# Fast attention path: output products, head turns and attention turns split into half-size pieces on a new schedule

A Trainium2 kernel in raw Bass, reviewed for correctness before it was run.

## The reference

~~~python
import numpy as np
import jax
import jax.numpy as jnp
def _softmax(x, axis=-1):
    return jax.nn.softmax(x, axis=axis)
def _gelu(x):
    return jax.nn.gelu(x, approximate=True)
def _silu(x):
    return jax.nn.silu(x)
def _sigmoid(x):
    return jax.nn.sigmoid(x)
def _layernorm(x, axis=-1, eps=1e-05):
    m = jnp.mean(x, axis=axis, keepdims=True)
    v = jnp.var(x, axis=axis, keepdims=True)
    return (x - m) / jnp.sqrt(v + eps)
def _scatter_add(tgt, idx, src, axis=0):
    return tgt.at[idx].add(src)
def _segment_sum(src, seg, n):
    return jax.ops.segment_sum(src, seg, n)
kernel_name = 'mk_prb_d1_jaxref_r8_c1e1c4'
def setup_inputs(seed: int=0):
    np.random.seed(seed)
    _w = jnp.asarray
    def _L0_attn_setup():
        import jax, jax.numpy as jnp
        import numpy as np
        D_MODEL = 128
        N_HEADS = 16
        HEAD_DIM = D_MODEL // N_HEADS
        D_LATENT = 32
        LAMBDA_DECAY = 0.01
        TIME_STEP = 0.01
        CLAMP = 10000.0
        def _reference_tuple_inner(x, Wq, Wk, Wv, Wo, W_down_kv, W_up_k, W_up_v):
            B, S, _ = x.shape
            q = x @ Wq
            k = x @ Wk
            v = x @ Wv
            latent_kv = (k + v) @ W_down_kv
            k_rec = latent_kv @ W_up_k
            v_rec = latent_kv @ W_up_v
            def heads(t):
                return t.reshape(B, S, N_HEADS, HEAD_DIM).transpose(0, 2, 1, 3)
            qh, kh, vh = (heads(q), heads(k_rec), heads(v_rec))
            scale = 1.0 / (jnp.sqrt(jnp.float32(D_MODEL)) + 1e-08)
            scores = jnp.einsum('bhqd,bhkd->bhqk', qh, kh) * scale
            scores = jnp.clip(jnp.nan_to_num(scores, nan=-1000000000.0), -CLAMP, CLAMP)
            idx = jnp.arange(S, dtype=jnp.float32)
            decay = jnp.exp(-LAMBDA_DECAY * TIME_STEP * jnp.abs(idx[:, None] - idx[None, :]))
            scores = scores * decay[None, None, :, :]
            scores = jnp.clip(jnp.nan_to_num(scores, nan=-1000000000.0), -CLAMP, CLAMP)
            attn = jax.nn.softmax(scores, axis=-1)
            out = jnp.einsum('bhqk,bhkd->bhqd', attn, vh)
            out = out.transpose(0, 2, 1, 3).reshape(B, S, D_MODEL)
            return (out @ Wo, latent_kv)
        key = jax.random.key(seed)
        ks = jax.random.split(key, 8)
        B, S = (2, 256)
        def w(k, i, o):
            return jax.random.normal(k, (i, o), dtype=jnp.float32) * 0.02
        return {'x': jax.random.normal(ks[0], (B, S, D_MODEL), dtype=jnp.float32), 'Wq': w(ks[1], D_MODEL, D_MODEL), 'Wk': w(ks[2], D_MODEL, D_MODEL), 'Wv': w(ks[3], D_MODEL, D_MODEL), 'Wo': w(ks[4], D_MODEL, D_MODEL), 'W_down_kv': w(ks[5], D_MODEL, D_LATENT), 'W_up_k': w(ks[6], D_LATENT, D_MODEL), 'W_up_v': w(ks[7], D_LATENT, D_MODEL)}
    _L0_attn_in = _L0_attn_setup()
    def _L0_ffn_setup():
        import jax, jax.numpy as jnp
        import numpy as np
        E = 8
        TOP_K = 2
        H = 128
        F = 512
        LN_EPS = 1e-12
        key = jax.random.key(seed)
        ks = jax.random.split(key, 9)
        s = lambda k, shape, scale: jax.random.normal(k, shape, dtype=jnp.float32) * scale
        return {'hidden_states': s(ks[0], (4, 256, H), 1.0), 'Wr': s(ks[1], (E, H), 0.02), 'br': jnp.zeros((E,), jnp.float32), 'W1': s(ks[2], (E, F, H), 0.02), 'b1': jnp.zeros((E, F), jnp.float32), 'W2': s(ks[3], (E, H, F), 0.02), 'b2': jnp.zeros((E, H), jnp.float32), 'ln_w': jnp.ones((H,), jnp.float32), 'ln_b': jnp.zeros((H,), jnp.float32)}
    _L0_ffn_in = _L0_ffn_setup()
    _d = {'L0_attn_x': _L0_attn_in['x'], 'L0_attn_Wq': _L0_attn_in['Wq'], 'L0_attn_Wk': _L0_attn_in['Wk'], 'L0_attn_Wv': _L0_attn_in['Wv'], 'L0_attn_Wo': _L0_attn_in['Wo'], 'L0_attn_W_down_kv': _L0_attn_in['W_down_kv'], 'L0_attn_W_up_k': _L0_attn_in['W_up_k'], 'L0_attn_W_up_v': _L0_attn_in['W_up_v'], 'L0_ffn_Wr': _L0_ffn_in['Wr'], 'L0_ffn_br': _L0_ffn_in['br'], 'L0_ffn_W1': _L0_ffn_in['W1'], 'L0_ffn_b1': _L0_ffn_in['b1'], 'L0_ffn_W2': _L0_ffn_in['W2'], 'L0_ffn_b2': _L0_ffn_in['b2'], 'L0_ffn_ln_w': _L0_ffn_in['ln_w'], 'L0_ffn_ln_b': _L0_ffn_in['ln_b']}
    _x0 = _d['L0_attn_x']
    _d['L0_attn_x'] = jax.random.normal(jax.random.fold_in(jax.random.key(seed), 1), (4, 512, 128), dtype=_x0.dtype)
    del _x0
    return _d
def reference(L0_attn_x, L0_attn_Wq, L0_attn_Wk, L0_attn_Wv, L0_attn_Wo, L0_attn_W_down_kv, L0_attn_W_up_k, L0_attn_W_up_v, L0_ffn_Wr, L0_ffn_br, L0_ffn_W1, L0_ffn_b1, L0_ffn_W2, L0_ffn_b2, L0_ffn_ln_w, L0_ffn_ln_b):
    def _L0_attn_ref(x, Wq, Wk, Wv, Wo, W_down_kv, W_up_k, W_up_v):
        import jax, jax.numpy as jnp
        import numpy as np
        D_MODEL = 128
        N_HEADS = 16
        HEAD_DIM = D_MODEL // N_HEADS
        D_LATENT = 32
        LAMBDA_DECAY = 0.01
        TIME_STEP = 0.01
        CLAMP = 10000.0
        def _reference_tuple_inner(x, Wq, Wk, Wv, Wo, W_down_kv, W_up_k, W_up_v):
            B, S, _ = x.shape
            q = x @ Wq
            k = x @ Wk
            v = x @ Wv
            latent_kv = (k + v) @ W_down_kv
            k_rec = latent_kv @ W_up_k
            v_rec = latent_kv @ W_up_v
            def heads(t):
                return t.reshape(B, S, N_HEADS, HEAD_DIM).transpose(0, 2, 1, 3)
            qh, kh, vh = (heads(q), heads(k_rec), heads(v_rec))
            scale = 1.0 / (jnp.sqrt(jnp.float32(D_MODEL)) + 1e-08)
            scores = jnp.einsum('bhqd,bhkd->bhqk', qh, kh) * scale
            scores = jnp.clip(jnp.nan_to_num(scores, nan=-1000000000.0), -CLAMP, CLAMP)
            idx = jnp.arange(S, dtype=jnp.float32)
            decay = jnp.exp(-LAMBDA_DECAY * TIME_STEP * jnp.abs(idx[:, None] - idx[None, :]))
            scores = scores * decay[None, None, :, :]
            scores = jnp.clip(jnp.nan_to_num(scores, nan=-1000000000.0), -CLAMP, CLAMP)
            attn = jax.nn.softmax(scores, axis=-1)
            out = jnp.einsum('bhqk,bhkd->bhqd', attn, vh)
            out = out.transpose(0, 2, 1, 3).reshape(B, S, D_MODEL)
            return (out @ Wo, latent_kv)
        return _reference_tuple_inner(x, Wq, Wk, Wv, Wo, W_down_kv, W_up_k, W_up_v)[0]
    def _L0_ffn_ref(hidden_states, Wr, br, W1, b1, W2, b2, ln_w, ln_b):
        import jax, jax.numpy as jnp
        import numpy as np
        E = 8
        TOP_K = 2
        H = 128
        F = 512
        LN_EPS = 1e-12
        bsz, seqlen, h = hidden_states.shape
        x = hidden_states.reshape(-1, h)
        logits = x @ Wr.T + br
        topk_vals, topk_idx = jax.lax.top_k(logits, TOP_K)
        topk_w = jax.nn.softmax(topk_vals, axis=-1)
        out = jnp.zeros_like(x)
        for e in range(E):
            cw = jnp.sum(topk_w * (topk_idx == e), axis=-1)
            y = jax.nn.gelu(x @ W1[e].T + b1[e], approximate=False) @ W2[e].T + b2[e]
            out = out + cw[:, None] * y
        z = out + x
        mu = jnp.mean(z, axis=-1, keepdims=True)
        var = jnp.mean(jnp.square(z - mu), axis=-1, keepdims=True)
        z = (z - mu) * jax.lax.rsqrt(var + LN_EPS) * ln_w + ln_b
        return z.reshape(bsz, seqlen, h)
    x = L0_attn_x
    xn = _layernorm(x, axis=-1)
    x = x + _L0_attn_ref(xn, L0_attn_Wq, L0_attn_Wk, L0_attn_Wv, L0_attn_Wo, L0_attn_W_down_kv, L0_attn_W_up_k, L0_attn_W_up_v) + _L0_ffn_ref(xn, L0_ffn_Wr, L0_ffn_br, L0_ffn_W1, L0_ffn_b1, L0_ffn_W2, L0_ffn_b2, L0_ffn_ln_w, L0_ffn_ln_b)
    return x
_drawn_inputs = setup_inputs
def setup_inputs(seed=0):
    import zlib
    import numpy as np
    out = dict(_drawn_inputs(seed))
    spreads = {'L0_ffn_br': (0.0, 0.1),
     'L0_ffn_b1': (0.0, 0.8),
     'L0_ffn_b2': (0.0, 0.511),
     'L0_ffn_ln_w': (1.0, 0.2),
     'L0_ffn_ln_b': (0.0, 0.323)}
    factors = {'L0_attn_Wq': 8.0,
     'L0_attn_Wk': 8.0,
     'L0_attn_Wv': 8.0,
     'L0_attn_Wo': 8.0,
     'L0_attn_W_down_kv': 8.0,
     'L0_attn_W_up_k': 8.0,
     'L0_attn_W_up_v': 8.0,
     'L0_ffn_W1': 2.927,
     'L0_ffn_W2': 2.674}
    for name, (base, spread) in spreads.items():
        noise = np.random.default_rng([zlib.crc32(name.encode()), seed]).standard_normal(out[name].shape)
        drawn = base * np.exp(spread * noise) if base else spread * noise
        out[name] = jnp.asarray(drawn.astype(out[name].dtype))
    for name, factor in factors.items():
        out[name] = (out[name] * factor).astype(out[name].dtype)
    return out
~~~

## The kernel before

This version passed the check below.

Parts that the change does not touch are left out, as marked.

~~~python
import concourse.bass as bass
from concourse import mybir
from contextlib import ExitStack
fp32 = mybir.dt.float32
bf16 = mybir.dt.bfloat16
i32 = mybir.dt.int32
ALU = mybir.AluOpType
ACT = mybir.ActivationFunctionType
AX = mybir.AxisListType
P = 128
B, S, D = 4, 512, 128
HEADS, HD = 16, 8
LATENT = 32
EXPERTS, F = 8, 512
QT = S // P
TILES = B * QT
PAIRS = B * HEADS
FC = F // P
CLAMP = 10000.0
SCALE = 1.0 / (float(D) ** 0.5 + 1e-8)
SLOTS = 2
SAFE = 64.0
GROUP = 4
GROUPS = PAIRS // GROUP
UNITS = 2 * PAIRS
DUOS = UNITS // 2
DUO_SLOTS = 4
SCORE_SLOTS = 3
OUT_BANK, TURN_BANK = 6, 7
OUTPUTS_AFTER, HEADS_AFTER, TURN_AFTER, NORMAL_AFTER = 4, 11, 13, 15
PARTS = 3
PRODUCTS = [(0, 0), (0, 1), (1, 0), (0, 2), (2, 0), (1, 1)]
ROW_STEP = 8
HEAD_ROWS = HD * ROW_STEP
COUPLES = HEADS // 2
RIGHT, LEFT, KEYS = 0, 1, 2
STACKED = len(PRODUCTS) * 16
SPLIT_STEPS = 10
TOP = 2
WORK = (TOP * TILES * P + EXPERTS * (P - 1)) // P
Y_PAIRS = (WORK + 1) // 2
PANEL = 2 * F + D + FC
VW = HD + 1
VL = D + EXPERTS
VL_TILES = 3
VL_BANKS = -(-TILES // VL_TILES)
ROUTED = (2 * VL_TILES, TILES)
X_SLOTS = 4
ROUNDER = 1.5 * 2.0 ** 30
HALF_TILE = (P - 1) / 2
HOT = 8
HOT_WIDE = P * HOT + WORK * TOP * TILES
UNIT = 2 * S
NORM_ROWS = 32
CHAIN = dict(identity=(0, D), wk=(D, 2 * D), wv=(2 * D, 3 * D), w_down=(3 * D, 3 * D + LATENT))
CHAIN_WIDE = 3 * D + LATENT
REST = {}
REST_WIDE = 0
# ... lines 59 to 63 left out
def build(nc, x_tiles, chain, w_up, w_router, rest, hot, weights, decay, fold, mend, out):
    with ExitStack() as ctx:
        def sb(name, shape, dt=fp32):
            return ctx.enter_context(nc.sbuf_tensor(name, shape, dt))
        def sem(name):
            return ctx.enter_context(nc.semaphore(name))
# ... lines 70 to 82 left out
        shared = sb("shared", [P, 8192])
        probs_fast = shared[:].rearrange("p (q c h n) -> p q c h n", q=DUO_SLOTS, c=2, h=2)
        x_rows = shared[:, 0:X_SLOTS * D].rearrange("p (a d) -> p a d", d=D)
        norm_test = shared[:, UNIT:UNIT + S]
# ... lines 87 to 124 left out
        kT_sb = sb("kT_sb", [D, TILES * P])
        v_sb = sb("v_sb", [P, TILES, HEADS, VW])
        attn = qT_sb[:].rearrange("p (t h d) -> p t h d", t=TILES, h=HEADS)
        fold_sb = sb("fold_sb", [P, 3, S])
# ... lines 129 to 143 left out
        starts_b = hot_b[:, P * HOT:HOT_WIDE].rearrange("p (j n) -> p j n", n=TOP * TILES)
        inv_fast = sb("inv_fast", [P, QT, GROUP, 1])
        stacked = sb("stacked", [P, 2, 3, COUPLES, S], bf16)
        stacked_words = stacked[:].rearrange("p b a j s -> p b (a j s)").bitcast(fp32)
# ... lines 148 to 166 left out
        ps = ctx.enter_context(nc.psum_tensor("ps", [P, 8, 512], fp32))
        q_scr = nc.dram_tensor("q_scr", (PAIRS, HD, S), fp32, kind="Internal").ap()
        k_scr = nc.dram_tensor("k_scr", (PAIRS, HD, S), fp32, kind="Internal").ap()
        xn_scr = nc.dram_tensor("xn_scr", (P * TILES, D), fp32, kind="Internal").ap()
        y_scr = nc.dram_tensor("y_scr", (P * WORK, D), fp32, kind="Internal").ap()
# ... lines 172 to 189 left out
        sel_ready, prefix_psum, rows_ready, tiles_hot, lanes_hot, source_psum, source_ready = (
            sem(n) for n in ("sel_ready", "prefix_psum", "rows_ready", "tiles_hot", "lanes_hot", "source_psum", "source_ready"))
        scores_ready, scores_read, max_ready, probs_ready = (
            sem(n) for n in ("scores_ready", "scores_read", "max_ready", "probs_ready"))
        probsT_psum, probsT_ready, attn_psum, attn_read = (
            sem(n) for n in ("probsT_psum", "probsT_ready", "attn_psum", "attn_read"))
        x_tile_in = [sem(f"x_tile_in{u}") for u in range(X_SLOTS)]
        y_out = [sem(f"y_out{u}") for u in range(2)]
        y_back = [sem(f"y_back{b}") for b in range(B)]
        xT_psum, xT_read, panel_ready, hT_psum, hidden_ready, y_psum, y_read = (
            sem(n) for n in ("xT_psum", "xT_read", "panel_ready", "hT_psum", "hidden_ready", "y_psum", "y_read"))
        combine_step, acc_ready = sem("combine_step"), sem("acc_ready")
        squares_ready, norms_psum, norms_read, checks_ready, checks_psum, flag_ready = (
            sem(n) for n in ("squares_ready", "norms_psum", "norms_read", "checks_ready", "checks_psum", "flag_ready"))
        parts_ready = [sem(f"{name}_parts_ready") for name in ("right", "left", "keys")]
        left_step = sem("left_step")
        rows_in = [[sem(f"{name}_rows_in{u}") for u in range(2)] for name in ("right", "left", "keys")]
        pool_step = sem("pool_step")
        fast_scores, fast_fixed, fast_probs, fast_used, fast_heads, fast_outT, fast_done, fast_step, out_clear = (
            sem(n) for n in ("fast_scores", "fast_fixed", "fast_probs", "fast_used", "fast_heads",
                             "fast_outT", "fast_done", "fast_step", "out_clear"))
        attnT_psum, attnT_ready, wo_psum, z_var, z_root, z_scaled, xb_step, rest_step, rest_ready, out_ready = (
            sem(n) for n in ("attnT_psum", "attnT_ready", "wo_psum", "z_var", "z_root", "z_scaled",
                             "xb_step", "rest_step", "rest_ready", "out_ready"))
        root_step = sem("root_step")
        STATS_AT = (62, 72, 86, 102)
        PROJECT_GROUPS = (9, 11, 13)
        PROJECT_AT = [TURN_AFTER + 2 * GROUP * group + 4 for group in PROJECT_GROUPS]
        LAST_TURN, LAST_ATTENTION, LAST_PROJECTION = (TURN_BANK, 0), (1, 2), (3, 4)
        HALF = S // 2
        MULTIPLY_AT = [n + 2 for n in PROJECT_AT]
        def score_bank(n):
            return 2 * ((n + 1) % SCORE_SLOTS)
        def batch_at(n, units, step=0):
            return units.index(n - step) if n - step in units else None
        def head_rows(ap, b):
            return ap[:, b * S:(b + 1) * S]
        def half_tiles(half):
            return slice(half * TILES // 2, (half + 1) * TILES // 2)
        def unit(n):
            duo, couple = divmod(n, 2)
            return duo // QT, duo % QT, couple
        def folding(tile):
            return RIGHT if tile < QT // 2 else LEFT
        def vl_place(t):
            return t // VL_TILES, t % VL_TILES * VL
        NORMS_AT, VERDICT_AT, CHECK_AT, FLAG_AT = 3, 6, 8, 10
        LEFT_AT = (10, 17, 24, 31)
        LEFT_STEPS = (0, 1, 3, 4, 6)
        FIRST_SPLIT_AT = 4
        Y_BANKS = (6, 7)
        block = ctx.enter_context(nc.Block())
        @block.gpsimd
        def _(pool):
            nc.gpsimd.memset(shift[0:1, 0:1], 1.0).then_inc(root_arg, 1)
            nc.gpsimd.memset(stacked_words[:, 0, :], 0.0).then_inc(rows_clear, 1)
            nc.gpsimd.memset(all_ones[:], 1.0).then_inc(ones_set, 1)
            nc.gpsimd.memset(v_sb[:, :, :, HD:VW], 1.0).then_inc(v_ones, 1)
            nc.gpsimd.memset(minus_half, -0.5).then_inc(xb_step, 1)
            pool.wait_ge(rest_in, 16)
# ... lines 250 to 254 left out
            def split_step(b, step):
                side, at = divmod(step, 5)
                kind, rows = ((RIGHT, qT_sb), (KEYS, kT_sb))[side]
                into, ready = parts[:, b % 2, kind], parts_ready[kind]
# ... lines 259 to 281 left out
            def split(b):
                for step in range(SPLIT_STEPS):
                    split_step(b, step)
            batch_tiles = lambda b: slice(b * QT, (b + 1) * QT)
            wide = lambda row: row.unsqueeze(1).to_broadcast([P, QT, D])
            def shift_again(b):
# ... lines 288 to 291 left out
            for i in range(WORK):
                if i >= X_SLOTS:
                    pool.wait_ge(xT_psum, i - X_SLOTS + 1)
                nc.gpsimd.indirect_dma_start(x_rows[:, i % X_SLOTS, :], None, xn_scr,
                                             bass.IndirectOffsetOnAxis(ap=source_i[:, i:i + 1], axis=0)).then_inc(x_tile_in[i % X_SLOTS], 16)
                step, odd = divmod(i - FIRST_SPLIT_AT, 2)
                if 0 <= step < SPLIT_STEPS and not odd:
                    split_step(0, step)
            def gather(b, n):
                t, c = b * QT + n // TOP, n % TOP
                at = c * TILES + t
                nc.gpsimd.indirect_dma_start(gathered[:, c, t, :], None, y_scr,
                                             bass.IndirectOffsetOnAxis(ap=y_row[:, at:at + 1], axis=0)).then_inc(y_back[b], 16)
            def combine_step_of(b, at):
# ... lines 306 to 392 left out
        def _(sp):
# ... lines 394 to 431 left out
            def store(tiles, count):
                sp.wait_ge(out_ready, count)
                sp.dma_start(out[:, tiles, :], z[:, tiles, :]).then_inc(stored, 16)
            with sp.If(fast == 1):
# ... lines 436 to 470 left out
        def _(pe):
            pe.wait_ge(chain_in, 3 * 16)
            nc.tensor.matmul(ps[0:LATENT, 0, 0:D], wdown, wkT, start=True, stop=False)
            nc.tensor.matmul(ps[0:LATENT, 0, 0:D], wdown, wvT, start=False, stop=True).then_inc(prep_psum, 1)
            pe.wait_ge(prep_copied, 1)
            nc.tensor.matmul(ps[:, 1, 0:2 * D], wlatT_sb[:], wup_sb[:], start=True, stop=True).then_inc(prep_psum, 1)
            def turn_tokens(b):
                pe.wait_ge(xn_ready, (b + 1) * QT // 2)
# ... lines 479 to 500 left out
            def project(b):
                tok = slice(b * S, (b + 1) * S)
                if b:
                    pe.wait_ge(qk_ready, 2 * b)
                nc.tensor.matmul(ps[:, 6, :], wq_cols, xnT[:, tok], start=True, stop=True)
                nc.tensor.matmul(ps[:, 7, :], wk_rec[:], xnT[:, tok], start=True, stop=True).then_inc(qk_psum, 1)
            def norms(round):
                pe.wait_ge(casts_ready, 1)
                pe.wait_ge(squares_ready, 4 * (round + 1))
                pe.wait_ge(v_ready, 3 + round)
                for n in range(4):
                    last = nc.tensor.matmul(ps[NORM_ROWS * n:NORM_ROWS * (n + 1), 2 + round, :], ones_b[:], squares[:, 4 * round + n, :],
                                            start=True, stop=True)
                last.then_inc(norms_psum, 1)
            pe.wait_ge(rest_in, 16)
# ... lines 516 to 520 left out
            tiles = ps[:, 0, 0:(TILES + 1) * EXPERTS].rearrange("p (t e) -> p t e", e=EXPERTS)
            nc.tensor.matmul(tiles[:, 0, :], below_b[:], sel[:, 0, :], start=True, stop=True, skip_group_check=True)
            for t in range(TILES):
                last = nc.tensor.matmul(tiles[:, t + 1:, :], all_ones[:], sel[:, t:t + 1, :].to_broadcast([P, TILES - t, EXPERTS]),
                                        start=(t == 0), stop=(t == TILES - 1), skip_group_check=True)
                if t == 0:
                    nc.tensor.matmul(tiles[:, 1:TILES, :], below_b[:], sel[:, 1:, :], start=False, stop=False, skip_group_check=True)
            last.then_inc(prefix_psum, 1)
            project(1)
# ... lines 530 to 533 left out
            for n in range(TOP * TILES):
                if n % HOT == 0:
                    pe.wait_ge(lanes_hot, n // HOT + 1)
                last = nc.tensor.matmul(ps[:, 1, 0:2 * WORK], lane_hot[:, n // HOT, :, n % HOT],
                                        tile_hot[:, 1:3, :, n].rearrange("p a j -> p (a j)"),
                                        start=(n == 0), stop=(n == TOP * TILES - 1))
# ... lines 540 to 542 left out
            def turn_places(i):
# ... lines 544 to 546 left out
                else:
                    pe.wait_ge(xT_read, i - 1)
                nc.tensor.transpose(ps[:, 4 + i % 2, 0:P], x_rows[:, i % X_SLOTS, :], ident).then_inc(xT_psum, 1)
            def widen(i):
                s = i % 2
# ... lines 552 to 557 left out
                for c in range(FC):
                    last = nc.tensor.matmul(ps[:, s, c * P:(c + 1) * P], panel[:, i % 4, c * P:(c + 1) * P], x_cols[:, s, :],
                                            start=True, stop=True)
                last.then_inc(hT_psum, 1)
            def narrow(i):
                pe.wait_ge(hidden_ready, i + 1)
                if i < 2:
                    pe.wait_ge(qk_ready, 2 * B)
                else:
                    pe.wait_ge(y_read, i - 1)
                for c in range(FC):
                    last = nc.tensor.matmul(ps[:, Y_BANKS[i % 2], 0:D], hidden[:, i % 2, c, :], panel[:, i % 4, F + c * D:F + (c + 1) * D],
                                            start=(c == 0), stop=(c == FC - 1))
                last.then_inc(y_psum, 1)
            for n in range(WORK + 1):
                if n == 1:
                    widen(0)
                if n < WORK:
                    turn_places(n)
                if n >= 2:
                    widen(n - 1)
                if 2 <= n < WORK:
                    narrow(n - 2)
                if n == NORMS_AT:
                    norms(1)
                if n == CHECK_AT:
                    pe.wait_ge(checks_ready, 1)
                    nc.tensor.transpose(ps[0:1, 2, 0:P], verdict[:, 0:1], ident)
                    nc.tensor.transpose(ps[0:1, 2, P:P + NORM_ROWS], verdict[0:NORM_ROWS, 1:2], ident[0:NORM_ROWS, 0:NORM_ROWS]).then_inc(checks_psum, 1)
            def turn_attention(b):
                for t in range(QT):
                    last = nc.tensor.transpose(ps[:, TURN_BANK, t * P:(t + 1) * P],
                                               attn[:, b * QT + t, :, :].rearrange("p h d -> p (h d)"), ident)
                last.then_inc(attnT_psum, 1)
            def project_attention(b):
                pe.wait_ge(attnT_ready, b + 1)
                for t in range(QT):
                    last = nc.tensor.matmul(ps[:, TURN_BANK, t * D:(t + 1) * D], attnT[:, b * QT + t, :], wo_sb,
                                            start=True, stop=True)
                last.then_inc(wo_psum, 1)
            pe.wait_ge(flag_ready, 1)
            fast = pe.value_load(flag[0:1, 0:1], min_val=0, max_val=1)
            with pe.If(fast == 1):
                def scores(n):
                    group, tile, couple = unit(n)
                    b, pair = divmod(2 * group + couple, COUPLES)
                    fold = folding(tile)
                    if n % (UNITS // B) == 0:
                        for kind in (RIGHT, KEYS):
                            pe.wait_ge(rows_in[kind][b % 2], (b // 2 + 1) * STACKED)
                    elif n % (UNITS // B) == QT:
                        pe.wait_ge(rows_in[LEFT][b % 2], (b // 2 + 1) * STACKED)
                    if n >= SCORE_SLOTS:
                        pe.wait_ge(fast_probs, n - SCORE_SLOTS + 1)
                    elif n == 1:
                        pe.wait_ge(xT_read, WORK)
                    for head in range(2):
                        rows = slice(head * HEAD_ROWS, (head + 1) * HEAD_ROWS)
                        last = nc.tensor.matmul(ps[:, score_bank(n) + head, :], stacked[rows, b % 2, KEYS, pair, tile * P:(tile + 1) * P],
                                                stacked[rows, b % 2, fold, pair, :], start=True, stop=True)
                    last.then_inc(fast_scores, 1)
                def outputs(duo):
                    group, tile, _ = unit(2 * duo)
                    pe.wait_ge(fast_probs, 2 * (duo + 1))
                    if tile == 0:
                        if group:
                            pe.wait_ge(fast_heads, group)
                        else:
                            pe.wait_ge(v_ones, 1)
                            pe.wait_ge(out_clear, 1)
                    for g in range(GROUP):
                        b, h = divmod(group * GROUP + g, HEADS)
                        last = nc.tensor.matmul(ps[32 * g:32 * g + VW, OUT_BANK, :], v_sb[:, b * QT + tile, h, :],
                                                probs_fast[:, duo % DUO_SLOTS, g // 2, g % 2, :],
                                                start=tile == 0, stop=tile == QT - 1, skip_group_check=True)
                    last.then_inc(fast_used, 1)
                def turn(group):
                    pe.wait_ge(fast_heads, group + 1)
                    if group:
                        pe.wait_ge(fast_done, group)
                    if group - 1 in PROJECT_GROUPS:
                        pe.wait_ge(out_ready, PROJECT_GROUPS.index(group - 1) + 1)
                    for t in range(QT):
                        last = nc.tensor.transpose(ps[:, TURN_BANK, t * P:(t + 1) * P], out_heads[:, t * P:(t + 1) * P], ident)
                    last.then_inc(fast_outT, 1)
                scores(0)
                narrow(WORK - 2)
                scores(1)
                narrow(WORK - 1)
                for n in range(UNITS + 4 * GROUP):
                    if 2 <= n < UNITS:
                        scores(n)
                    duo, odd = divmod(n - OUTPUTS_AFTER, 2)
                    if 0 <= duo < DUOS and not odd:
                        outputs(duo)
                    group, at = divmod(n - TURN_AFTER, 2 * GROUP)
                    if 0 <= group < GROUPS - 1 and at == 0:
                        turn(group)
                    if (b := batch_at(n, PROJECT_AT)) is not None:
                        pe.wait_ge(fast_done, PROJECT_GROUPS[b] + 1)
                        turn_attention(b)
                    if (b := batch_at(n, MULTIPLY_AT)) is not None:
                        project_attention(b)
                for half in range(2):
                    pe.wait_ge(fast_heads, GROUPS + half)
                    if half == 0:
                        pe.wait_ge(fast_done, GROUPS - 1)
                    for t in (2 * half, 2 * half + 1):
                        last = nc.tensor.transpose(ps[:, LAST_TURN[half], t * P:(t + 1) * P], out_heads[:, t * P:(t + 1) * P], ident)
                    last.then_inc(fast_outT, 1)
                for half in range(2):
                    pe.wait_ge(fast_done, GROUPS + half)
                    for t in (2 * half, 2 * half + 1):
                        last = nc.tensor.transpose(ps[:, LAST_ATTENTION[half], t * P:(t + 1) * P],
                                                   attn[:, TILES - QT + t, :, :].rearrange("p h d -> p (h d)"), ident)
                    last.then_inc(attnT_psum, 1)
                for half in range(2):
                    pe.wait_ge(attnT_ready, B + half)
                    for t in (2 * half, 2 * half + 1):
                        last = nc.tensor.matmul(ps[:, LAST_PROJECTION[half], t * D:(t + 1) * D], attnT[:, TILES - QT + t, :], wo_sb,
                                                start=True, stop=True)
                    last.then_inc(wo_psum, 1)
            with pe.Else():
                narrow(WORK - 2)
                narrow(WORK - 1)
                pe.wait_ge(y_read, WORK)
                def pair_scores(pair, u, t):
                    s = t % SLOTS
                    nc.tensor.matmul(ps[:, s, :], q_head[:, u, t * P:(t + 1) * P], k_head[:, u, :],
                                     start=True, stop=True).then_inc(scores_ready, 1)
                def transposes(s):
                    for k in range(QT):
                        last = nc.tensor.transpose(ps[:, 2 + s, k * P:(k + 1) * P], probs[:, s, k * P:(k + 1) * P], ident[:])
                    last.then_inc(probsT_psum, 1)
                def pair_outputs(b, h, s):
                    for k in range(QT):
                        last = nc.tensor.matmul(ps[:, 4 + s, 0:HD], probsT[:, s, k * P:(k + 1) * P],
                                                v_sb[:, bass.ds(b * QT + k, 1), bass.ds(h, 1), 0:HD], start=(k == 0), stop=(k == QT - 1))
                    last.then_inc(attn_psum, 1)
                with pe.Fori(0, B) as b, pe.Fori(0, HEADS // SLOTS) as m:
# ... lines 698 to 709 left out
                for b in range(B):
                    if b:
                        pe.wait_ge(out_ready, b)
                    turn_attention(b)
                    project_attention(b)
        @block.scalar
        def _(act):
# ... lines 717 to 749 left out
            def keep_values(bank):
                first, count = bank * VL_TILES, min(VL_TILES, TILES - bank * VL_TILES)
                nc.scalar.copy(v_sb[:, first:first + count, :, 0:HD],
                               ps[:, bank, 0:count * VL].rearrange("p (k w) -> p k w", w=VL)[:, :, 0:D].rearrange(
                                   "p k (h d) -> p k h d", h=HEADS)).then_inc(v_ready, 1)
# ... lines 755 to 798 left out
            def copy_attention(b):
                act.wait_ge(attnT_psum, b + 1)
                nc.scalar.copy(attnT[:, b * QT:(b + 1) * QT, :],
                               ps[:, TURN_BANK, :].rearrange("p (t f) -> p t f", t=QT)).then_inc(attnT_ready, 1)
            act.wait_ge(flag_ready, 1)
            fast = act.value_load(flag[0:1, 0:1], min_val=0, max_val=1)
            with act.If(fast == 1):
                for n in range(UNITS):
# ... lines 807 to 812 left out
                    if duo >= DUO_SLOTS and couple == 0:
                        act.wait_ge(fast_used, duo - DUO_SLOTS + 1)
                    nc.scalar.activation(probs_fast[:, duo % DUO_SLOTS, couple, :, :], ps[:, score_bank(n):score_bank(n) + 2, :],
                                         ACT.Exp).then_inc(fast_probs, 1)
                for half in range(2):
                    tiles = slice(2 * half, 2 * half + 2)
                    act.wait_ge(attnT_psum, B + half)
                    nc.scalar.copy(attnT[:, TILES - QT + tiles.start:TILES - QT + tiles.stop, :],
                                   ps[:, LAST_ATTENTION[half], :].rearrange("p (t f) -> p t f", t=QT)[:, tiles, :]).then_inc(attnT_ready, 1)
# ... lines 822 to 834 left out
        def _(v):
            steps = [0]
            def then(ins, signal=dve):
                steps[0] += signal is dve
                ins.then_inc(signal, 1)
                v.wait_ge(signal, steps[0] if signal is dve else 1)
            def input_stats(b):
                v.wait_ge(x_in[b], 16)
# ... lines 843 to 845 left out
            def input_variance(half):
# ... lines 847 to 849 left out
                then(last)
                nc.vector.tensor_scalar(newton[:, 1, at], mv[:, at, 1], 1e-5, None, ALU.add).then_inc(var_ready, 1)
            def input_root(half):
                at = half_tiles(half)
# ... lines 854 to 895 left out
            for part, tiles in enumerate((slice(0, ROUTED[0]), slice(ROUTED[0], TILES))):
                v.wait_ge(vl_psum, part + 1)
                if part == 0:
                    add_router_bias(slice(0, 2), VL_TILES).then_inc(logits_ready, 1)
                else:
                    add_router_bias(slice(VL_BANKS - 1, VL_BANKS), TILES - (VL_BANKS - 1) * VL_TILES)
                    add_router_bias(slice(2, VL_BANKS - 1), VL_TILES).then_inc(logits_ready, 1)
                v.wait_ge(logits_ready, part + 1)
                top_one(tiles, logits[:, tiles, :], top[:, 0, tiles], first[:, tiles, :])
# ... lines 905 to 1000 left out
            for n in range(WORK):
# ... lines 1002 to 1009 left out
                if n == FLAG_AT:
                    decide()
                for b, start in enumerate(LEFT_AT):
                    if n - start in LEFT_STEPS:
                        split_left(b, LEFT_STEPS.index(n - start))
            def token_stats(b):
                v.wait_ge(acc_ready, b + 1)
# ... lines 1017 to 1019 left out
            def token_variance(b):
# ... lines 1021 to 1023 left out
                then(last)
                nc.vector.tensor_scalar(newton[:, 0, tiles[0]:tiles[-1] + 1], mv[:, tiles[0]:tiles[-1] + 1, 1], 1e-12, None,
                                        ALU.add).then_inc(z_var, 1)
            def add_projection(b):
                tiles = slice(b * QT, (b + 1) * QT)
                v.wait_ge(wo_psum, b + 1)
                v.wait_ge(rest_ready, b + 1)
                nc.vector.tensor_tensor(z[:, tiles, :], ps[:, TURN_BANK, :].rearrange("p (t d) -> p t d", d=D), z[:, tiles, :],
                                        ALU.add).then_inc(out_ready, 1)
            fast = v.value_load(flag[0:1, 0:1], min_val=0, max_val=1)
            steps_before = steps[0]
            with v.If(fast == 1):
                v.wait_ge(fold_in, 2 * 16)
                def mend(n):
                    _, tile, _ = unit(n)
                    if folding(tile) == RIGHT:
                        queries, mends = slice(0, (tile + 1) * P), slice((1 - tile) * P, 2 * P)
                    else:
                        queries, mends = slice(tile * P, S), slice(2 * P, (6 - tile) * P)
                    v.wait_ge(fast_scores, n + 1)
                    both = ps[:, score_bank(n):score_bank(n) + 2, queries]
                    nc.vector.tensor_tensor(both, both, mend_sb[:, mends].unsqueeze(1).to_broadcast([P, 2, mends.stop - mends.start]),
                                            ALU.mult).then_inc(fast_fixed, 1)
                def heads(group):
                    v.wait_ge(fast_used, QT * (group + 1))
                    if group:
                        v.wait_ge(fast_outT, group)
                    nc.vector.tensor_copy(out_heads[:], ps[:, OUT_BANK, :]).then_inc(fast_heads, 1)
                def normalise(group):
                    b, h = divmod(group * GROUP, HEADS)
                    v.wait_ge(fast_outT, group + 1)
                    turned = ps[:, TURN_BANK, :].rearrange("p (t g w) -> p t g w", t=QT, g=GROUP)
                    nc.vector.reciprocal(inv_fast[:], turned[:, :, :, HD:VW]).then_inc(fast_step, 1)
                    v.wait_ge(fast_step, group + 1)
                    nc.vector.tensor_tensor(attn[:, b * QT:(b + 1) * QT, h:h + GROUP, :], turned[:, :, :, 0:HD],
                                            inv_fast[:].to_broadcast([P, QT, GROUP, HD]), ALU.mult).then_inc(fast_done, 1)
                def keep_attention(b):
                    v.wait_ge(attnT_psum, b + 1)
                    nc.vector.tensor_copy(attnT[:, b * QT:(b + 1) * QT, :],
                                          ps[:, TURN_BANK, :].rearrange("p (t f) -> p t f", t=QT)).then_inc(attnT_ready, 1)
                add_bias(WORK - 2)
                mend(0)
                add_bias(WORK - 1)
                mend(1)
                v.wait_ge(y_read, WORK)
                nc.vector.memset(ps[:, OUT_BANK, :], 0.0).then_inc(out_clear, 1)
                for n in range(UNITS + 4 * GROUP):
                    group, at = divmod(n - HEADS_AFTER, 2 * GROUP)
                    if 0 <= group < GROUPS - 1 and at == 0:
                        heads(group)
                    if 2 <= n < UNITS:
                        mend(n)
                    group, at = divmod(n - NORMAL_AFTER, 2 * GROUP)
                    if 0 <= group < GROUPS - 1 and at == 0:
                        normalise(group)
                    if (b := batch_at(n, STATS_AT)) is not None:
                        token_stats(b)
                    if (b := batch_at(n, STATS_AT, 1)) is not None:
                        token_variance(b)
                    if (b := batch_at(n, PROJECT_AT, 1)) is not None:
                        keep_attention(b)
                    if (b := batch_at(n, MULTIPLY_AT, 1)) is not None:
                        add_projection(b)
                v.wait_ge(fast_used, QT * GROUPS)
                v.wait_ge(fast_outT, GROUPS - 1)
                for half in range(2):
                    queries = slice(half * HALF, (half + 1) * HALF)
                    nc.vector.tensor_copy(out_heads[:, queries], ps[:, OUT_BANK, queries]).then_inc(fast_heads, 1)
                for half in range(2):
                    tiles = slice(2 * half, 2 * half + 2)
                    v.wait_ge(fast_outT, GROUPS + half)
                    turned = ps[:, LAST_TURN[half], :].rearrange("p (t g w) -> p t g w", t=QT, g=GROUP)[:, tiles]
                    nc.vector.reciprocal(inv_fast[:, tiles], turned[:, :, :, HD:VW]).then_inc(fast_step, 1)
                    v.wait_ge(fast_step, GROUPS + half)
                    nc.vector.tensor_tensor(attn[:, TILES - QT + tiles.start:TILES - QT + tiles.stop, HEADS - GROUP:HEADS, :],
                                            turned[:, :, :, 0:HD], inv_fast[:, tiles].to_broadcast([P, 2, GROUP, HD]),
                                            ALU.mult).then_inc(fast_done, 1)
                v.wait_ge(rest_ready, B)
                for half in range(2):
                    tiles = slice(TILES - QT + 2 * half, TILES - QT + 2 * half + 2)
                    v.wait_ge(wo_psum, B + half)
                    nc.vector.tensor_tensor(z[:, tiles, :], ps[:, LAST_PROJECTION[half], :].rearrange("p (t d) -> p t d", d=D)[:, 2 * half:2 * half + 2, :],
                                            z[:, tiles, :], ALU.add).then_inc(out_ready, 1)
            with v.Else():
                add_bias(WORK - 2)
                add_bias(WORK - 1)
                v.wait_ge(decay_in, 16)
                base = 0
                LOOP = 3
                with v.Fori(0, B) as b, v.Fori(0, HEADS) as h:
                    n = b * HEADS + h
                    for t in range(QT):
# ... lines 1116 to 1123 left out
                        v.wait_ge(gen_step, step * LOOP + (base + 2))
                        nc.vector.tensor_scalar(neg_max[:, s:s + 1], row_max[:, s:s + 1], -1.0, None, ALU.mult).then_inc(max_ready, 1)
                        v.wait_ge(probs_ready, step + 1)
                        nc.vector.reciprocal(inv_sum[:, s:s + 1], row_sum[:, s:s + 1]).then_inc(gen_step, 1)
                        v.wait_ge(gen_step, step * LOOP + (base + 3))
                        v.wait_ge(attn_psum, step + 1)
                        nc.vector.tensor_scalar(attn[:, bass.ds(b * QT + t, 1), bass.ds(h, 1), :], ps[:, 4 + s, 0:HD].unsqueeze(1).unsqueeze(1), inv_sum[:, s:s + 1], None,
                                                ALU.mult).then_inc(attn_read, 1)
                steps[0] = steps_before
# ... lines 1133 to 1137 left out
NAMES = ["L0_attn_x", "L0_attn_Wq", "L0_attn_Wk", "L0_attn_Wv", "L0_attn_Wo", "L0_attn_W_down_kv",
         "L0_attn_W_up_k", "L0_attn_W_up_v", "L0_ffn_Wr", "L0_ffn_br", "L0_ffn_W1", "L0_ffn_b1",
         "L0_ffn_W2", "L0_ffn_b2", "L0_ffn_ln_w", "L0_ffn_ln_b"]
def kernel(**inputs):
# ... lines 1142 to 1155 left out
    columns = dict(
        wq=by_dim(wq), wo=wo, b_router=spread(b_r), ln_w=spread(ln_w), ln_b=spread(ln_b),
        below=np.triu(np.ones((P, P), np.float32), 1), place=lanes[:, None],
        earlier=spread((experts[None, :] < experts[:, None]).astype(np.float32)),
        starts=spread(np.arange(WORK) * P),
        tile_of=spread(np.tile(np.arange(TILES), TOP)),
        head_ones=np.eye(HEADS, NORM_ROWS, dtype=np.float32)[by_dim(np.repeat(np.arange(HEADS), HD)[None])[0]],
        ranking=spread(EXPERTS - experts))
    at = np.arange(S, dtype=np.float32)
    hot = np.concatenate([np.repeat(-lanes, HOT), np.repeat(np.arange(WORK) * P, TOP * TILES)]).astype(np.float32)
    hot = (hot.view(np.uint32) >> 16).astype(np.uint16).view(np.float32)
    arrays = {
# ... lines 1168 to 1173 left out
        "weights": np.concatenate([
            w1.transpose(2, 0, 1),
            w2.reshape(EXPERTS, D, FC, P).transpose(3, 0, 2, 1).reshape(P, EXPERTS, FC * D),
            np.broadcast_to(b2[None], (P, EXPERTS, D)),
            b1.reshape(EXPERTS, FC, P).transpose(2, 0, 1)], axis=2),
        "decay": np.exp(np.float32(-0.01 * 0.01) * np.abs(at[:, None] - at[None, :])),
# ... lines 1180 to 1185 left out
    aps = [nc.dram_tensor(n, a.shape, mybir.dt.from_np(a.dtype), kind="ExternalInput").ap() for n, a in arrays.items()]
    out = nc.dram_tensor("out", (P, TILES, D), fp32, kind="ExternalOutput").ap()
# ... lines 1188 to 1191 left out
~~~

## The change

The change smooths TensorE's work in the fast attention loop. Each weighted-value product over 512 queries is cut into two 256-query halves, and each set of four transposes into two pairs, so that a smaller piece stands between successive score matmuls. `OUTPUTS_AT` places the eight output pieces of a group. The head copy, turn and normalisation each move one unit later, and the batch projection is respaced to make room for its own split turn.

~~~diff
--- before.py
+++ after.py
@@ -26,9 +26,10 @@
 DUOS = UNITS // 2
 DUO_SLOTS = 4
 SCORE_SLOTS = 3
 OUT_BANK, TURN_BANK = 6, 7
-OUTPUTS_AFTER, HEADS_AFTER, TURN_AFTER, NORMAL_AFTER = 4, 11, 13, 15
+HEADS_AFTER, TURN_AFTER, NORMAL_AFTER = 12, 14, 16
+OUTPUTS_AT = (5, 6, 7, 7, 8, 9, 10, 11)
 PARTS = 3
 PRODUCTS = [(0, 0), (0, 1), (1, 0), (0, 2), (2, 0), (1, 1)]
 ROW_STEP = 8
 HEAD_ROWS = HD * ROW_STEP
@@ -213,12 +214,12 @@
                              "xb_step", "rest_step", "rest_ready", "out_ready"))
         root_step = sem("root_step")
         STATS_AT = (62, 72, 86, 102)
         PROJECT_GROUPS = (9, 11, 13)
-        PROJECT_AT = [TURN_AFTER + 2 * GROUP * group + 4 for group in PROJECT_GROUPS]
+        PROJECT_AT = [NORMAL_AFTER + 2 * GROUP * group + 1 for group in PROJECT_GROUPS]
         LAST_TURN, LAST_ATTENTION, LAST_PROJECTION = (TURN_BANK, 0), (1, 2), (3, 4)
         HALF = S // 2
-        MULTIPLY_AT = [n + 2 for n in PROJECT_AT]
+        MULTIPLY_AT = [n + 3 for n in PROJECT_AT]
         def score_bank(n):
             return 2 * ((n + 1) % SCORE_SLOTS)
         def batch_at(n, units, step=0):
             return units.index(n - step) if n - step in units else None
@@ -583,13 +584,14 @@
                 if n == CHECK_AT:
                     pe.wait_ge(checks_ready, 1)
                     nc.tensor.transpose(ps[0:1, 2, 0:P], verdict[:, 0:1], ident)
                     nc.tensor.transpose(ps[0:1, 2, P:P + NORM_ROWS], verdict[0:NORM_ROWS, 1:2], ident[0:NORM_ROWS, 0:NORM_ROWS]).then_inc(checks_psum, 1)
-            def turn_attention(b):
-                for t in range(QT):
+            def turn_attention(b, tiles=range(QT)):
+                for t in tiles:
                     last = nc.tensor.transpose(ps[:, TURN_BANK, t * P:(t + 1) * P],
                                                attn[:, b * QT + t, :, :].rearrange("p h d -> p (h d)"), ident)
-                last.then_inc(attnT_psum, 1)
+                if QT - 1 in tiles:
+                    last.then_inc(attnT_psum, 1)
             def project_attention(b):
                 pe.wait_ge(attnT_ready, b + 1)
                 for t in range(QT):
                     last = nc.tensor.matmul(ps[:, TURN_BANK, t * D:(t + 1) * D], attnT[:, b * QT + t, :], wo_sb,
@@ -615,48 +617,55 @@
                         rows = slice(head * HEAD_ROWS, (head + 1) * HEAD_ROWS)
                         last = nc.tensor.matmul(ps[:, score_bank(n) + head, :], stacked[rows, b % 2, KEYS, pair, tile * P:(tile + 1) * P],
                                                 stacked[rows, b % 2, fold, pair, :], start=True, stop=True)
                     last.then_inc(fast_scores, 1)
-                def outputs(duo):
+                def outputs(duo, half):
                     group, tile, _ = unit(2 * duo)
+                    queries = slice(half * HALF, (half + 1) * HALF)
                     pe.wait_ge(fast_probs, 2 * (duo + 1))
-                    if tile == 0:
+                    if tile == 0 and half == 0:
                         if group:
                             pe.wait_ge(fast_heads, group)
                         else:
                             pe.wait_ge(v_ones, 1)
                             pe.wait_ge(out_clear, 1)
                     for g in range(GROUP):
                         b, h = divmod(group * GROUP + g, HEADS)
-                        last = nc.tensor.matmul(ps[32 * g:32 * g + VW, OUT_BANK, :], v_sb[:, b * QT + tile, h, :],
-                                                probs_fast[:, duo % DUO_SLOTS, g // 2, g % 2, :],
-                                                start=tile == 0, stop=tile == QT - 1, skip_group_check=True)
-                    last.then_inc(fast_used, 1)
-                def turn(group):
-                    pe.wait_ge(fast_heads, group + 1)
-                    if group:
-                        pe.wait_ge(fast_done, group)
-                    if group - 1 in PROJECT_GROUPS:
-                        pe.wait_ge(out_ready, PROJECT_GROUPS.index(group - 1) + 1)
-                    for t in range(QT):
+                        last = nc.tensor.matmul(ps[32 * g:32 * g + VW, OUT_BANK, queries], v_sb[:, b * QT + tile, h, :],
+                                                probs_fast[:, duo % DUO_SLOTS, g // 2, g % 2, queries],
+                                                start=tile == 0 and half == 0, stop=tile == QT - 1, skip_group_check=True)
+                    if half:
+                        last.then_inc(fast_used, 1)
+                def turn(group, half):
+                    if half == 0:
+                        pe.wait_ge(fast_heads, group + 1)
+                        if group:
+                            pe.wait_ge(fast_done, group)
+                        if group - 1 in PROJECT_GROUPS:
+                            pe.wait_ge(out_ready, PROJECT_GROUPS.index(group - 1) + 1)
+                    for t in (2 * half, 2 * half + 1):
                         last = nc.tensor.transpose(ps[:, TURN_BANK, t * P:(t + 1) * P], out_heads[:, t * P:(t + 1) * P], ident)
-                    last.then_inc(fast_outT, 1)
+                    if half:
+                        last.then_inc(fast_outT, 1)
                 scores(0)
                 narrow(WORK - 2)
                 scores(1)
                 narrow(WORK - 1)
                 for n in range(UNITS + 4 * GROUP):
                     if 2 <= n < UNITS:
                         scores(n)
-                    duo, odd = divmod(n - OUTPUTS_AFTER, 2)
-                    if 0 <= duo < DUOS and not odd:
-                        outputs(duo)
+                    for piece, after in enumerate(OUTPUTS_AT):
+                        group, at = divmod(n - after, 2 * GROUP)
+                        if 0 <= group < GROUPS and at == 0:
+                            outputs(QT * group + piece // 2, piece % 2)
                     group, at = divmod(n - TURN_AFTER, 2 * GROUP)
-                    if 0 <= group < GROUPS - 1 and at == 0:
-                        turn(group)
+                    if 0 <= group < GROUPS - 1 and at < 2:
+                        turn(group, at)
                     if (b := batch_at(n, PROJECT_AT)) is not None:
                         pe.wait_ge(fast_done, PROJECT_GROUPS[b] + 1)
-                        turn_attention(b)
+                        turn_attention(b, (0, 1))
+                    if (b := batch_at(n, PROJECT_AT, 1)) is not None:
+                        turn_attention(b, (2, 3))
                     if (b := batch_at(n, MULTIPLY_AT)) is not None:
                         project_attention(b)
                 for half in range(2):
                     pe.wait_ge(fast_heads, GROUPS + half)
@@ -1079,9 +1088,9 @@
                     if (b := batch_at(n, STATS_AT)) is not None:
                         token_stats(b)
                     if (b := batch_at(n, STATS_AT, 1)) is not None:
                         token_variance(b)
-                    if (b := batch_at(n, PROJECT_AT, 1)) is not None:
+                    if (b := batch_at(n, PROJECT_AT, 2)) is not None:
                         keep_attention(b)
                     if (b := batch_at(n, MULTIPLY_AT, 1)) is not None:
                         add_projection(b)
                 v.wait_ge(fast_used, QT * GROUPS)
~~~

## The check

The check is the build for the chip, then a run in the instruction-level simulator with its race detector on. The run must end, and the outputs must be finite and agree with the reference within bounds. The ways it can end:

A. it passes
B. a data race: two accesses to the same memory (SBUF, PSUM or DRAM) that nothing orders, a PSUM bank conflict among them
C. a semaphore race: a wait that different increments can meet, or an increment or clear that is not ordered with a wait and can change what the wait sees
D. deadlock or hang: instructions wait on each other for ever, whether the build finds the cycle, the simulator stops, or the run times out
E. NaN or inf turns up in an output or on the way
F. wrong values: finite, but they differ from the reference by more than the check allows
G. a read of memory that was never written or still holds another tile's data, or an access out of bounds
H. the build refuses the kernel: no space, an operand or instruction that the hardware rules do not allow, or a check of the builder such as low-precision accumulation
I. the chip stops the program with an error

## The review, before the run

Sizes: `GROUPS` = 16, `UNITS` = 128, eight units per group, loop n = 0..143.

**OUT_BANK accumulation (most delicate).** All four quadrants of bank 6 now hold two column halves, and only `start=tile == 0 and half == 0` starts. By the Trainium skill's PSUM page, a start clears the bits of the whole 2 KiB bank on the quadrants it writes.
- Tile 0 half 0 clears columns 0–511 of its quadrant and writes 0–255. Half 1 has no start, finds clear bits and overwrites 256–511.
- Tiles 1–3 add in both halves. A start on half 1 would have wiped half 0's bits, and the code avoids that.
- The heads g use partitions `32 * g`, which are separate quadrants.
- `skip_group_check=True` remains, so the early `stop` on tile 3 half 0 is harmless.
- Partitions 9–31 of each quadrant keep the zeros of the `out_clear` memset.

**Piece schedule.** For group g the pieces fall at 8g+5, 6, 7, 7, 8, 9, 10, 11, and the next group starts at 8g+13. Modulo 8 only 7 repeats, and there piece 2 precedes piece 3. Every half 0 precedes its half 1, and the duos stay in order. Group 15 ends at 131, below 144. Negative `divmod` gives a negative group, which the guard rejects.

**fast_used.** `if half` gives one increment per duo, 64 in all, as `QT * (group + 1)`, `duo - DUO_SLOTS + 1` and `QT * GROUPS` expect. PE completes in order, so half 1 covers half 0. Duo d finishes by unit 2d+6. Its probability slot is rewritten by ACT unit 2d+8, which PE first depends on at `scores(2d+11)`. There is no cycle.

**Bank 6 hand-over.** `heads(g)` on DVE at 8g+12 waits for PE's 8g+11. PE's first piece of g+1, at 8g+13, waits `fast_heads` ≥ g+1. Half 1 needs no wait of its own because it follows half 0 on PE. The piece at 8g+11 needs ACT unit 8g+7, hence `mend(8g+7)`, which is earlier on DVE.

**out_heads.** The turn halves read it at 8g+14 and 8g+15, and the increment comes with half 1. `heads(g+1)` at 8g+20 waits `fast_outT` ≥ g+1. The tail waits for 15, and `turn(14, 1)` runs at 127.

**Bank 7 around projections.**
- `PROJECT_AT` is still 89, 105, 121; `MULTIPLY_AT` becomes 92, 108, 124.
- First batch: `turn(9)` at 87; `normalise(9)` at 88; `turn_attention` at 89 (waiting `fast_done` ≥ 10) and 90; `keep_attention` at 91 (`attnT_psum`).
- Then `project_attention` at 92 (`attnT_ready`); `add_projection` at 93 (`wo_psum`); `turn(10, 0)` at 94 (`out_ready` ≥ 1).
- The other batches are 16 units later each. The last `add_projection` is at 125, before `turn(14, 0)` at 126.
- An ordinary turn waits `fast_done` ≥ g, from DVE's 8g+8. No reader of bank 7 falls between the two halves of any turn.

**Deadlock.** Each PE wait inside the loop that leads to DVE points to a DVE unit with a lower n, and each DVE wait on PE to a PE unit with the same or a lower n. Where n is equal (`mend(n)` on `scores(n)`), scores come first in PE's unit. `rest_ready` is needed one unit later than before, so that wait only loosens.

**Counts at the end.** `fast_heads` is 15 + 2, `fast_done` 15 + 2, `attnT_psum` 3 + 2, `attnT_ready` 3 + 2. All match the unchanged tail.

**Slow path.** `turn_attention(b)` uses `range(QT)`, which contains `QT - 1`, so it still increments once per batch.

**Shapes and numerics.** The halves are [9, 256] outputs from a [128, 256] moving operand, within one bank. The order of summation over tiles is unchanged.

The place that deserves least trust is half 1 of tile 0, which relies on half 0's whole-bank clear. The kernel's route from stale data to a wrong sum would be there, but the zero-region rule covers it. A small remaining risk is a use of the removed name `OUTPUTS_AFTER` in lines not shown.

A 90%, B 2%, C 1%, D 2%, E 0.5%, F 2.5%, G 0.5%, H 1%, I 0.5%

Forecast: A.

## The result

The version passed the check. It also gave the right result on a Trainium2 chip.

## An earlier try

An earlier version of this change gave wrong values:

~~~text
output 0 (4, 512, 128): relative error 1.708e-01 (under 2e-2 is asked for); farthest at (2, 207, 91): 4.495271682739258 for -3.824310779571533
~~~

From that version to this one:

~~~diff
--- before.py
+++ after.py
@@ -626,19 +626,19 @@
                         if group:
                             pe.wait_ge(fast_heads, group)
                         else:
                             pe.wait_ge(v_ones, 1)
                             pe.wait_ge(out_clear, 1)
                     for g in range(GROUP):
                         b, h = divmod(group * GROUP + g, HEADS)
                         last = nc.tensor.matmul(ps[32 * g:32 * g + VW, OUT_BANK, queries], v_sb[:, b * QT + tile, h, :],
                                                 probs_fast[:, duo % DUO_SLOTS, g // 2, g % 2, queries],
-                                                start=tile == 0, stop=tile == QT - 1, skip_group_check=True)
+                                                start=tile == 0 and half == 0, stop=tile == QT - 1, skip_group_check=True)
                     if half:
                         last.then_inc(fast_used, 1)
                 def turn(group, half):
                     if half == 0:
                         pe.wait_ge(fast_heads, group + 1)
                         if group:
                             pe.wait_ge(fast_done, group)
                         if group - 1 in PROJECT_GROUPS:
                             pe.wait_ge(out_ready, PROJECT_GROUPS.index(group - 1) + 1)
~~~

## Why

**The start flag in bank 6 decides the numbers.** Both column halves of a head share one PSUM bank and one quadrant, and the line is `start=tile == 0 and half == 0`. The Trainium skill's "PSUM — Partial Sum Buffer" page says that a starting matmul clears the written-bits, not the data, of the whole 2 KiB bank on the quadrants it writes. A later matmul without start overwrites where the bit is clear and adds where it is set.
- Tile 0, half 0 clears the bits and writes columns 0–255.
- Tile 0, half 1 has no start, finds its bits clear and overwrites columns 256–511, so nothing of the previous group leaks in.
- Tiles 1 to 3 find both halves' bits set and add.

**The earlier try settles this place.** It differs only in `start=tile == 0`, so half 1 of tile 0 also started.
- That cleared the bits of columns 0–255 and left their data.
- Tile 1's half 0 then overwrote tile 0's sum instead of adding to it.
- Queries 0–255 lost the 128 keys of tile 0, in the value sums and in the column of ones alike. The result was a softmax over 384 keys: finite and wrong.

The run gave a relative error of 1.708e-01, farthest at position 207, which lies in the first half. One changed expression turned that into a pass.

**Counts stay one per whole piece of work.** `if half:` before `last.then_inc(fast_used, 1)` keeps one increment per duo. DVE's `v.wait_ge(fast_used, QT * (group + 1))` and ACT's `act.wait_ge(fast_used, duo - DUO_SLOTS + 1)` therefore keep their meaning. An increment from both halves would let DVE copy bank 6 while the last piece of a group still writes it (not run). The same guard on `fast_outT` makes `normalise` wait for both pairs of transposes. `if QT - 1 in tiles:` does this for `attnT_psum`, and still gives one increment under the default `range(QT)`.

**Bank 6 between groups.** The last piece of group g falls at unit 8g+11, `heads(g)` on DVE at 8g+12, and the first piece of the next group at 8g+13. The order is held by `v.wait_ge(fast_used, QT * (group + 1))` before the copy and `pe.wait_ge(fast_heads, group)` after it, not by the unit numbers. Half 1 follows half 0 on PE and needs no wait of its own.

**Bank 7 around a projection.**
- For the first batch `normalise(9)` is at 88 and the two halves of `turn_attention` are at 89 and 90.
- `keep_attention` is at 91, `project_attention` at 92 and `add_projection` at 93.
- `turn(10, 0)` is at 94, held by the `out_ready` wait.

The slack is small. With `add_projection` at 95, PE at 94 would hold at `out_ready` before issuing `scores(95)`. DVE would wait for those scores in `mend(95)` before reaching the addition, and neither could go on (not run).

**Not settled.** The earlier try's single changed line lies inside `with pe.If(fast == 1)` and changed the output, so the check's inputs took the fast branch. No run shown exercises the other branch. No timing is shown, so any gain in speed is open.

## On a chip

A simulator pass leaves open whether the silicon's written-bits behave as modelled, and by the Trainium skill's "PSUM — Partial Sum Buffer" page the chip raises no error when one group's start clears another's bits. Here the result also states a right answer on a Trainium2 chip. Nothing shown says that the slow branch ran there, so it stays open on the chip too.

## The review in hindsight

The forecast was right, and the deciding step was this: "Tile 0 half 0 clears columns 0–511 of its quadrant and writes 0–255. Half 1 has no start, finds clear bits and overwrites 256–511." It applied the clear to the whole bank rather than to the columns written.

The review then added "A start on half 1 would have wiped half 0's bits, and the code avoids that." That is the fault of the earlier try, named from the code alone. It also chose tile 0's half 1 as the place of least trust, and the one-line difference between the two versions sits there.

The closing remark's "stale data" concerns another fault than the earlier try's: without half 0's whole-bank clear, half 1 could add to what bank 6 held before, while the earlier try lost a fresh partial sum by overwriting it. One wording is loose: "`turn(9)` at 87" names only the second half; the first is at 86. This does not change the argument. The doubt about a leftover `OUTPUTS_AFTER` was closed by the passing build and run.

## What to carry to other kernels

When an accumulating matmul is cut into column pieces that share a PSUM bank and quadrant, check that in each round of accumulation no matmul after the first issued there carries the start flag while an earlier piece still has products to come. A second start clears the first piece's written-bits, and the next product into that piece's columns overwrites its sum, on the chip without any error. Trace the bits per column through the accumulation steps, because the damage appears at the next product into the cleared columns (here tile 1's) and not at the extra start.
